# A change to a kernel

A Trainium2 kernel in raw Bass. Each change is traced through the code before it is run; then its result is given, and at the end why.

## The inputs

The reference program's inputs, by name, type and shape:

~~~text
L0_attn_a_x: float32 [8, 256, 128]
L0_attn_a_W_in: float32 [128, 512]
L0_attn_a_conv_w: float32 [256, 1, 4]
L0_attn_a_conv_b: float32 [256]
L0_attn_a_W_x: float32 [256, 96]
L0_attn_a_W_dt: float32 [64, 256]
L0_attn_a_b_dt: float32 [256]
L0_attn_a_W_out: float32 [256, 128]
L0_attn_a_A_log: float32 [256, 16]
L0_attn_a_D: float32 [256]
L0_attn_b_A_log: float32 [64]
L0_attn_b_B: float32 [64, 128]
L0_attn_b_C: float32 [128, 64]
L0_attn_b_D: float32 [128]
L0_attn_b_delta: float32 [128]
L0_attn_b_gamma: float32 [128]
L0_attn_b_beta: float32 [128]
L0_attn_b_freq_align: float32 [128]
L0_attn_b_reward: float32 [128]
L0_ffn_gate_W: float32 [8, 128]
L0_ffn_gate_b: float32 [8]
L0_ffn_wi_W: float32 [512, 128]
L0_ffn_wi_b: float32 [512]
L0_ffn_wo_W: float32 [128, 512]
L0_ffn_wo_b: float32 [128]
L0_ffn_lora_A: float32 [8, 4, 128]
L0_ffn_lora_B: float32 [8, 512, 4]
L1_attn_a_w_qkv: float32 [384, 128]
L1_attn_a_w_out: float32 [128, 128]
L1_attn_a_b_out: float32 [128]
L1_attn_b_Wq: float32 [128, 128]
L1_attn_b_bq: float32 [128]
L1_attn_b_Wk: float32 [128, 128]
L1_attn_b_Wv: float32 [128, 128]
L1_attn_b_bv: float32 [128]
L1_attn_b_Wo: float32 [128, 128]
L1_attn_b_bo: float32 [128]
L1_ffn_Wqkv: float32 [384, 128]
L1_ffn_bqkv: float32 [384]
L1_ffn_Wo: float32 [128, 128]
L1_ffn_bo: float32 [128]
L1_ffn_g1: float32 [128]
L1_ffn_be1: float32 [128]
L1_ffn_g2: float32 [128]
L1_ffn_be2: float32 [128]
L1_ffn_Wg: float32 [8, 128]
L1_ffn_W1: float32 [8, 128, 512]
L1_ffn_b1: float32 [8, 512]
L1_ffn_W2: float32 [8, 512, 128]
L1_ffn_b2: float32 [8, 128]
~~~

## The kernel

This version passes the check below. Parts that the changes do not touch are left out, as marked.

~~~python
from contextlib import ExitStack
import concourse.bass as bass
import numpy as np
from concourse import mybir
ALU = mybir.AluOpType
ACT = mybir.ActivationFunctionType
AX = mybir.AxisListType
F32 = mybir.dt.float32
BF16 = mybir.dt.bfloat16
P = 128
BATCH, SEQ, DIM = 8, 256, 128
TOK = BATCH * SEQ
TILES = TOK // P
BANK = 512
GROUPS = TOK // BANK
GT = TILES // GROUPS
EPS = 1e-5
CONV = 4
PAD = CONV - 1
DIN, NST, DTR = 256, 16, 64
CH = DIN // P
HALVES = 2
HB = BATCH // HALVES
HT = TOK // HALVES
LNST = 64
TOEPLITZ_LOADS = 8
FF, FT = 512, 4
EXP, RANK = 8, 4
ER = EXP * RANK
HEADS, HD = 16, 8
# ... lines 31 to 34 left out
NPG = SEQ // PG
SORTED = (TOK + EXP * (P - 1)) // P
# ... lines 37 to 40 left out
    def sb(name, shape, dt=F32):
        return ctx.enter_context(nc.sbuf_tensor(name, shape, dt))
    m.x = sb("x_res", [P, TILES, DIM])
    m.xn = sb("x_norm", [P, TILES, DIM])
    m.xt = sb("x_norm_t", [P, BATCH, PAD + SEQ])
    m.ident = sb("ident", [P, P])
    m.identb = sb("identb", [P, P], BF16)
    m.stats = sb("ln_stats", [P, TILES, 6])
    m.mv = sb("ln_mean_var", [P, TILES, 2])
    m.ve = sb("ln_var_eps", [P, TILES])
    m.rstd = sb("ln_rstd", [P, TILES])
# ... lines 52 to 54 left out
    m.ones = sb("ones_row", [P, P])
    m.ps = ctx.enter_context(nc.psum_tensor("psum", [P, 8, BANK], F32))
    return m
def sems(nc, ctx, names, prefix=""):
    held = {n: ctx.enter_context(nc.semaphore(prefix + n)) for n in names.split()}
    def clear():
        for h in held.values():
            nc.gpsimd.sem_clear(h)
    ctx.callback(clear)
    return held
# ... lines 65 to 86 left out
    def sb(name, shape, dt=F32):
        return ctx.enter_context(nc.sbuf_tensor(name, shape, dt))
# ... lines 89 to 122 left out
    w.before = late("sort_before", P)
# ... lines 124 to 126 left out
    w.m_rows = rows_late("m_rows", 5, DIM)
# ... lines 128 to 139 left out
def setup(nc, m, ctx, dram):
# ... lines 141 to 146 left out
    m.kernel_dram = kernel_dram = nc.dram_tensor("kernel_scratch", (DIM, 2 * P), F32, kind="Internal").ap()
    with ExitStack() as own:
        def sb(name, shape, dt=F32):
            return own.enter_context(nc.sbuf_tensor(name, shape, dt))
# ... lines 151 to 218 left out
def group_stats(nc, dve, m, src, g, step):
    tiles = slice(g * GT, (g + 1) * GT)
    for t in range(g * GT, (g + 1) * GT):
        ins = nc.vector.bn_stats(m.stats[:, t, :], src[:, t, :])
    ins.then_inc(step, 1)
    dve.wait_ge(step, 3 * g + 1)
    for t in range(g * GT, (g + 1) * GT):
        ins = nc.vector.bn_aggr(m.mv[:, t, :], m.stats[:, t, :])
    ins.then_inc(step, 1)
    dve.wait_ge(step, 3 * g + 2)
    nc.vector.tensor_scalar(m.nmean[:, tiles], m.mv[:, tiles, 0], -1.0, None, ALU.mult)
    nc.vector.tensor_scalar(m.ve[:, tiles], m.mv[:, tiles, 1], EPS, None, ALU.add).then_inc(step, 1)
def group_power(nc, pool, m, g, step, power):
    tiles = slice(g * GT, (g + 1) * GT)
    pool.wait_ge(step, 3 * g + 3)
    nc.gpsimd.tensor_tensor(m.rstd[:, tiles], m.ve[:, tiles], m.mhalf[:, tiles], ALU.pow).then_inc(power, 1)
def group_scale(nc, dve, m, y, g, power, done):
    dve.wait_ge(power, g + 1)
    for t in range(g * GT, (g + 1) * GT):
        ins = nc.vector.tensor_scalar(y[:, t, :], y[:, t, :], m.mv[:, t, 0:1], m.rstd[:, t:t + 1], ALU.subtract, ALU.mult)
    ins.then_inc(done, 1)
def group_shift(nc, pool, m, g, power, shift):
    tiles = slice(g * GT, (g + 1) * GT)
# ... lines 242 to 246 left out
        ins = nc.scalar.activation(dst[:, t, :], src[:, t, :], ACT.Identity, scale=m.rstd[:, t:t + 1],
                                   bias=m.shift[:, t:t + 1])
# ... lines 249 to 286 left out
def state_space(nc, m):
    w = m.w
    UNITS, SLOTS, ROWS_AHEAD = CH * NST, 4, 8
    with ExitStack() as own:
        def sb(name, shape, dt=F32):
            return own.enter_context(nc.sbuf_tensor(name, shape, dt))
# ... lines 293 to 314 left out
        ps = m.ps
# ... lines 316 to 558 left out
def lora_ffn(nc, m, name, prefetch=None):
    w = m.w
    with ExitStack() as own:
        def sb(n, shape, dt=F32):
            return own.enter_context(nc.sbuf_tensor(f"{name}_{n}", shape, dt))
        logits_t = sb("logits_t", [P, BANK])
# ... lines 565 to 569 left out
        order = sb("order", [P, EXP])
        h = sb("h", [P, 2, FT, BANK])
        k = sems(nc, own, "order g lc dc lt st hot ht dt hp h o x", f"{name}_")
        ps = m.ps
        DOWN, LOG, LOG_TOK, HOT = 0, 1, 2, 3
        hidden_banks = (4, 5, 6, 7, 2, 3)
        HB_N = len(hidden_banks)
# ... lines 577 to 595 left out
            def second(pe, g):
                pe.wait_ge(k["h"], FT * (g + 1))
                if g >= 2:
                    pe.wait_ge(k["x"], g - 1)
                for t in range(GT):
                    for f in range(FT):
                        ins = nc.tensor.matmul(ps[:, g % 2, t * P:(t + 1) * P], h[:, g % 2, f, t * P:(t + 1) * P],
                                               w.wo[:, f, :], start=(t == 0 and f == 0), stop=(f == FT - 1),
                                               skip_group_check=True)
                ins.then_inc(k["o"], 1)
# ... lines 606 to 697 left out
        src = bass.AP(m.kernel_dram.tensor, c * n * 2 * P, [[1, P], [2 * P, n], [1, P]])
# ... lines 699 to 702 left out
        def sb(name, shape, dt=F32):
            return own.enter_context(nc.sbuf_tensor(name, shape, dt))
# ... lines 705 to 708 left out
        yt = sb("lc_y_t", [P, 2, BANK])
# ... lines 710 to 712 left out
        ps = m.ps
# ... lines 714 to 816 left out
def attention(nc, m, name, dram, a, rope):
    JS, GS = 4, HEADS // 4
    KT = SEQ // P
    PARTS, STACKS, SLOTS = 3, 3, 3
# ... lines 821 to 824 left out
    LAG, HALF = 5, HEADS // 2
    STEPS = BATCH * JS
    VJ = 2 * GS * 32 + 16
    SCALE = float(HD) ** -0.5
# ... lines 829 to 835 left out
    order = []
# ... lines 837 to 843 left out
    with ExitStack() as own:
        def sb(n, shape, dt=F32):
            return own.enter_context(nc.sbuf_tensor(f"{name}_{n}", shape, dt))
# ... lines 847 to 855 left out
        zero = sb("zero", [P, KT, HEADS])
# ... lines 857 to 864 left out
        put, got = (k["put0"], k["put1"]), (k["got0"], k["got1"], k["got2"])
        q_dram = nc.dram_tensor(f"{name}_q_parts", (2, PARTS, HD, HEADS, SEQ), BF16, kind="Internal").ap()
        k_dram = nc.dram_tensor(f"{name}_k_parts", (2, PARTS, PARTS, HD, HEADS, SEQ), BF16, kind="Internal").ap()
        ps = m.ps
# ... lines 869 to 882 left out
        def pe_project(pe, b, ws, done):
            for n, wt in enumerate(ws):
                ins = nc.tensor.matmul(misc[:, n * SEQ:(n + 1) * SEQ], wt[:], m.xt[:, b, PAD:], start=(n == 0), stop=True,
                                       skip_group_check=True)
# ... lines 887 to 900 left out
        def pe_sq(pe, s, i):
# ... lines 902 to 906 left out
            for c in range(2):
                bank = ps[:, slot(unit) + c, :].rearrange("p (g t) -> p g t", g=2)
                if MASKED:
                    lo, hi = first_key[i], key_end[i]
                    nc.tensor.matmul(bank[:, :, lo:hi], m.identb[:], a.mask_q[:, i:i + 1, lo:hi].to_broadcast([P, 2, hi - lo]),
                                     start=True, stop=False, skip_group_check=True)
                for g in range(2):
                    h = GS * j + 2 * c + g
                    ins = nc.tensor.matmul(bank[:, g, 0:key_end[i]], q_stack[0:MAXROW, r, h, i * P:(i + 1) * P],
                                           k_stack[0:MAXROW, r, h, 0:key_end[i]], start=(g == 0 and not MASKED), stop=True,
                                           skip_group_check=True)
# ... lines 918 to 924 left out
        def pe_st(pe, s, i):
# ... lines 926 to 930 left out
            lo = query_lo[i]
            for c in range(2):
                bank = ps[:, slot(unit) + c, :].rearrange("p (g t) -> p g t", g=2)
                if MASKED:
                    hi = end_query[i]
# ... lines 936 to 942 left out
        def pe_pv(pe, s, i):
# ... lines 944 to 949 left out
            lo, region = query_lo[i], (j // 2) * SEQ
            for g in range(GS):
                first = 2 * GS * 32 * (j % 2) + 32 * (GS * (j // 2) + g)
                ins = nc.tensor.matmul(ps[32 * g:32 * g + 32, OB, region + lo:region + SEQ], v[:, b % 2, i, first:first + 32],
                                       e[:, s % 2, i, g, lo:], start=(j == 0 and i == 0), stop=(i == KT - 1),
                                       skip_group_check=True)
# ... lines 956 to 974 left out
        with nc.Block() as block:
# ... lines 976 to 1022 left out
            def _(pe):
# ... lines 1024 to 1030 left out
                for t in range(STEPS + LAG + JS):
                    w, j, st = t // JS, t % JS, t - LAG
# ... lines 1033 to 1076 left out
            def _(dve):
# ... lines 1078 to 1082 left out
                def split_max(b, half):
                    done, heads = k[f"ms{half}"], slice(half * HALF, (half + 1) * HALF)
                    src, rest, dst = mx[:, :, heads], res[:, :, heads], split[:, half]
# ... lines 1086 to 1107 left out
                def add(b):
                    dve.wait_ge(k["out"], b + 1)
                    dve.wait_ge(k["bias"], 1)
                    xs = m.x[:, 2 * b:2 * b + 2, :]
# ... lines 1112 to 1151 left out
            def _(act):
                def evacuate(b, n):
                    done, evacuated = ((k["qp"], k["qe"]), (k["kp"], k["ke"]))[n]
# ... lines 1155 to 1164 left out
                    if n == 0:
                        nc.scalar.activation(qk[:, b % 2, n, :], misc[:, 0:SEQ], ACT.Identity,
                                             bias=a.bq[:, 0:1]).then_inc(evacuated, 1)
                    else:
                        nc.scalar.activation(qk[:, b % 2, n, :], misc[:, 0:SEQ], ACT.Copy).then_inc(evacuated, 1)
                def exponent(s, i):
                    unit, lo = ("st", s, i), query_lo[i]
# ... lines 1172 to 1202 left out
                for t in range(STEPS + LAG + JS):
                    w, j, st = t // JS, t % JS, t - LAG
# ... lines 1205 to 1280 left out
def batch_attention(nc, m, name, prefetch=None):
    w = m.w
    SCALE = float(MHD) ** -0.5
    with ExitStack() as own:
        def sb(n, shape, dt=F32):
            return own.enter_context(nc.sbuf_tensor(f"{name}_{n}", shape, dt))
# ... lines 1287 to 1300 left out
        ps = m.ps
# ... lines 1302 to 1310 left out
        def pool_x(pool, g, r):
            if not (isinstance(g, int) and g <= 1):
                pool.wait_ge(k["vp"], g - 1)
            nc.gpsimd.tensor_copy(xg[:, r, :].rearrange("p (b t) -> p b t", b=BATCH), cols(m.xt[:, :, PAD:], g))\
                .then_inc(k["xc"], 1)
# ... lines 1316 to 1320 left out
        def pe_scores(pe, g, r):
# ... lines 1322 to 1327 left out
            nc.tensor.matmul(ps[:, SC + r, :], qg[:, r, :], keys, start=False, stop=True,
                             skip_group_check=True).then_inc(k["sc"], 1)
# ... lines 1330 to 1344 left out
        def pe_step(pe, g, r, last=False):
            if not last:
                pe_scores(pe, g + 1, 1 - r)
            if not (isinstance(g, int) and g == 0):
                pe_turn(pe, g - 1, 1 - r)
                pe_v(pe, g - 1, 1 - r)
            if not (isinstance(g, int) and g <= 1):
                pe_pv(pe, g - 2, r)
# ... lines 1353 to 1366 left out
        def dve_step(dve, g, r, last):
            if not last:
                dve_max(dve, g + 1, 1 - r)
            dve_norm(dve, g, r)
        def act_exp(act, g, r):
# ... lines 1372 to 1374 left out
            for h in range(MH):
                ins = nc.scalar.activation(pr[:, r, h, :], ps[:, SC + r, h * P:(h + 1) * P], ACT.Exp,
                                           bias=nb[:, r, h:h + 1], scale=SCALE, accum_out=sums[:, r, h:h + 1])
# ... lines 1378 to 1389 left out
        def act_out(act, g, r):
            act.wait_ge(k["pv"], g + 1)
            act.wait_ge(k["qe"], 2 * GROUPS)
            nc.scalar.activation(cols(ot, g), ps[:, OT + r, 0:P].rearrange("p (b t) -> p b t", b=BATCH), ACT.Identity,
                                 bias=w.m_bqkv[:, 2:3]).then_inc(k["oe"], 1)
        def act_step(act, g, r, last=False):
            if not last:
                act_exp(act, g + 1, 1 - r)
            if not (isinstance(g, int) and g == 0):
                act_turn(act, g - 1, 1 - r)
                act_v(act, g - 1, 1 - r)
            if not (isinstance(g, int) and g <= 1):
                act_out(act, g - 2, r)
        LOOPS = (NPG - 4) // 2
        with nc.Block() as block:
# ... lines 1405 to 1468 left out
            def _(act):
                for g in range(GROUPS):
                    act.wait_ge(k["qp"], g + 1)
                    nc.scalar.activation(qt[:, 2 * g:2 * g + 2, :], ps[:, g, :].rearrange("p (b t) -> p b t", b=2),
                                         ACT.Identity, bias=w.m_bqkv[:, 0:1]).then_inc(k["qe"], 1)
                act.wait_ge(k["kb"], 1)
                for g in range(GROUPS // 2):
                    act.wait_ge(k["qp"], GROUPS + g + 1)
                    for h in range(MH):
                        ins = nc.scalar.activation(km[:, h, 2 * g:2 * g + 2, :],
                                                   ps[:, 4 + g, :].rearrange("p (b t) -> p b t", b=2), ACT.Identity,
                                                   bias=kb[:, h:h + 1], scale=w.head_rows[:, h:h + 1])
# ... lines 1481 to 1483 left out
                act_step(act, 0, 0)
                act_step(act, 1, 1)
                with act.Fori(0, LOOPS) as i:
                    act_step(act, i * 2 + 2, 0)
                    act_step(act, i * 2 + 3, 1)
                act_step(act, NPG - 2, 0)
                act_step(act, NPG - 1, 1, last=True)
                act_turn(act, NPG - 1, 1)
                act_v(act, NPG - 1, 1)
                act_out(act, NPG - 2, 0)
                act_out(act, NPG - 1, 1)
                for g in range(GROUPS):
                    act.wait_ge(k["yt"], g + 1)
                    nc.scalar.activation(m.xt[:, 2 * g:2 * g + 2, PAD:],
                                         ps[:, 4 + g, :].rearrange("p (b t) -> p b t", b=2), ACT.Identity,
                                         scale=w.m_gb[:, 0:1], bias=w.m_gb[:, 1:2])
            @block.gpsimd
            def _(pool):
# ... lines 1502 to 1504 left out
                pool_x(pool, 0, 0)
                pool_q(pool, 2, 0)
                pool_x(pool, 1, 1)
                with pool.Fori(0, LOOPS) as i:
                    pool_q(pool, i * 2 + 3, 1)
                    pool_x(pool, i * 2 + 2, 0)
                    pool_q(pool, i * 2 + 4, 0)
                    pool_x(pool, i * 2 + 3, 1)
                pool_q(pool, NPG - 1, 1)
                pool_x(pool, NPG - 2, 0)
                pool_x(pool, NPG - 1, 1)
                nc.gpsimd.tensor_tensor(y[:], y[:], w.m_rows[:, 0:1, :].to_broadcast([P, TILES, DIM]),
                                        ALU.add).then_inc(k["rs"], 1)
                for g in range(GROUPS):
                    group_power(nc, pool, m, g, k["st"], k["pw"])
def load_experts(nc, m, ctx, dram):
    def sb(name, shape, dt=F32):
        return ctx.enter_context(nc.sbuf_tensor(name, shape, dt))
    e = m.experts = Net()
    e.w1 = sb("e_w1", [P, EXP, FF])
# ... lines 1525 to 1539 stand in the diff
        BR = EXP * (FF + DIM) // P
        logits_t = sb("logits_t", [P, BANK])
        logits = sb("logits", [P, TILES, EXP])
        best = sb("best", [P, TILES])
        hot = sb("hot", [P, TILES, EXP])
        order = sb("order", [P, EXP])
        total = sb("total", [P, EXP, TILES])
        upto = sb("upto", [P, EXP, TILES])
        over = sb("over", [P, EXP, TILES])
        need = sb("need", [P, EXP])
        end = sb("end", [P, EXP])
        at = sb("at", [P, EXP, TILES])
        place = sb("place", [P, TILES, EXP])
        rank = sb("rank", [P, TILES])
        row = sb("row", [P, TILES], mybir.dt.uint32)
# ... lines 1555 to 1660 stand in the diff
                if first:
# ... lines 1662 to 1683 stand in the diff
                        tiles = slice(g * GT, (g + 1) * GT)
                        sp.wait_ge(k["formed"], g + 1)
                        sp.dma_start(by_token[:, tiles, :], m.x[:, tiles, :]).then_inc(k["out"], 16)
# ... lines 1687 to 1700 stand in the diff
                nc.tensor.matmul(ps[:, 7, P:2 * P], m.ones[:], choices, start=False, stop=True,
                                 skip_group_check=True).then_inc(k["cnt"], 1)
                pe.wait_ge(e.loaded, 32)
# ... lines 1704 to 1733 stand in the diff
                nc.vector.tensor_copy(logits[:].rearrange("p (g c) e -> p c g e", c=GT),
                                      ps[:, 6, :].rearrange("p (c g e) -> p c g e", c=GT, e=32)[:, :, :, 0:EXP])\
                    .then_inc(k["st"], 1)
                pick_first(nc, dve, k["st"], 1, k["order"], logits, best, hot, order)
                dve.wait_ge(k["cnt"], 1)
                before_p = ps[:, 7, 0:P].rearrange("p (t e) -> p t e", e=EXP)
                in_tile = ps[:, 7, P:2 * P].rearrange("p (t e) -> p e t", e=EXP)
                nc.vector.tensor_copy(total[:], in_tile).then_inc(k["sorted"], 1)
                dve.wait_ge(k["sorted"], 1)
                nc.vector.tensor_tensor_scan(upto[:].rearrange("p e t -> p (e t)"), w.sort_not_first[:],
                                             total[:].rearrange("p e t -> p (e t)"), 0.0, ALU.mult, ALU.add)\
                    .then_inc(k["sorted"], 1)
                dve.wait_ge(k["sorted"], 2)
                nc.vector.tensor_tensor(over[:], upto[:, :, TILES - 1:TILES].to_broadcast([P, EXP, TILES]),
                                        w.sort_multiples[:].rearrange("p (a t) -> p a t", a=1)
                                        .to_broadcast([P, EXP, TILES]), ALU.is_gt).then_inc(k["sorted"], 1)
                nc.vector.tensor_tensor(at[:], upto[:], total[:], ALU.subtract).then_inc(k["sorted"], 1)
                dve.wait_ge(k["sorted"], 3)
                nc.vector.tensor_reduce(need[:], over[:], AX.X, ALU.add).then_inc(k["sorted"], 1)
                dve.wait_ge(k["sorted"], 5)
                nc.vector.tensor_tensor_scan(end[:], m.ones[:, 0:EXP], need[:], 0.0, ALU.mult, ALU.add)\
                    .then_inc(k["sorted"], 1)
                dve.wait_ge(k["sorted"], 6)
                nc.vector.tensor_tensor(need[:], end[:], need[:], ALU.subtract).then_inc(k["sorted"], 1)
                dve.wait_ge(k["sorted"], 7)
                nc.vector.scalar_tensor_tensor(out=at[:], in0=need[:].rearrange("p (e a) -> p e a", a=1)
                                               .to_broadcast([P, EXP, TILES]), scalar=float(P), in1=at[:],
                                               op0=ALU.mult, op1=ALU.add).then_inc(k["sorted"], 1)
                dve.wait_ge(k["sorted"], 8)
                nc.vector.tensor_tensor(place[:], at[:].rearrange("p e t -> p t e"), before_p, ALU.add)\
                    .then_inc(k["sorted"], 1)
                dve.wait_ge(k["sorted"], 9)
                nc.vector.tensor_tensor(place[:], place[:], hot[:], ALU.mult).then_inc(k["sorted"], 1)
                dve.wait_ge(k["sorted"], 10)
                nc.vector.tensor_reduce(rank[:], place[:], AX.X, ALU.add).then_inc(k["sorted"], 1)
                dve.wait_ge(k["sorted"], 11)
                nc.vector.tensor_copy(row[:], rank[:]).then_inc(k["sorted"], 1)
                nc.vector.tensor_tensor(passed[:], end[0:1, :].rearrange("p (a e) -> p a e", a=1)
                                        .to_broadcast([1, SORTED, EXP]),
                                        w.sort_tiles[0:1, :].rearrange("p (t a) -> p t a", a=1)
                                        .to_broadcast([1, SORTED, EXP]), ALU.is_le).then_inc(k["sorted"], 1)
                dve.wait_ge(k["sorted"], 13)
                nc.vector.tensor_reduce(idf[:], passed[:], AX.X, ALU.add).then_inc(k["sorted"], 1)
                dve.wait_ge(k["sorted"], 14)
                nc.vector.tensor_scalar(ids[:], idf[:], float(EXP - 1), None, ALU.min).then_inc(k["ids"], 1)
                if first:
                    dve.wait_ge(k["bl"], 16)
                    nc.vector.tensor_copy(bias_parts[:, 0, :], bias_rows[:]).then_inc(k["bz"], 1)
                    dve.wait_ge(k["bz"], 1)
                    nc.vector.tensor_tensor(bias_rest[:], bias_rows[:], bias_parts[:, 0, :], ALU.subtract)\
                        .then_inc(k["bz"], 1)
                    dve.wait_ge(k["bz"], 2)
                    nc.vector.tensor_copy(bias_parts[:, 1, :], bias_rest[:]).then_inc(k["bz"], 1)
# ... lines 1787 to 1818 stand in the diff
            @block.gpsimd
            def _(pool):
                nc.gpsimd.iota(order[:], [[-1, EXP]], base=EXP, channel_multiplier=0,
# ... lines 1822 to 1860 stand in the diff
        setup(nc, m, ctx, dram)
        layernorm(nc, m, "ln0")
        state_space(nc, m)
        with ExitStack() as conv:
            m.toeplitz = conv.enter_context(nc.sbuf_tensor("toeplitz", [P, DIM, P], F32))
            layernorm(nc, m, "ln1")
            lora_ffn(nc, m, "f1", prefetch=lambda sp: load_toeplitz(sp, m))
            layernorm(nc, m, "ln2", transposed=False)
            long_conv(nc, m)
        layernorm(nc, m, "ln3")
        lora_ffn(nc, m, "f2")
        layernorm(nc, m, "ln4")
        attention(nc, m, "at1", dram, m.w.a1, True)
        layernorm(nc, m, "ln5")
        batch_attention(nc, m, "ba1", prefetch=load_experts(nc, m, ctx, dram))
# ... lines 1876 to 1881 left out
def lay_out(inputs):
# ... lines 1883 to 1887 left out
    d = {
# ... lines 1889 to 1904 left out
        "gate": np.concatenate([g["L0_ffn_lora_A"].reshape(ER, DIM).T, g["L0_ffn_gate_W"].T,
                                np.zeros((DIM, 32 - EXP), np.float32)], axis=1),
# ... lines 1907 to 1918 left out
    half = (np.arange(0, HD, 2, dtype=np.float32) / np.float32(HD)).astype(np.float32)
# ... lines 1920 to 1961 left out
def kernel(**inputs):
# ... lines 1963 to 1966 left out
    for name, a in lay_out(inputs).items():
        arrays[f"in_{name}_dram"] = a
        dram[name] = nc.dram_tensor(f"in_{name}_dram", a.shape, mybir.dt.from_np(a.dtype), kind="ExternalInput").ap()
# ... lines 1970 to 1972 left out
~~~

## The check

Each version is built for the chip and then run in the instruction-level simulator with its race detector on. The run must end, and the outputs must be finite and agree with the reference within bounds. A version can fail by a data race, a semaphore race, a deadlock, NaN or inf, wrong values, a read of memory that it has not written, or a refusal by the build. The simulator fills memory that was never written with NaN and refuses most reads of bytes that still belong to an earlier tile.

## Change 1, to the kernel above

~~~diff
--- before.py
+++ after.py
@@ -1525,15 +1525,18 @@
     e.w2 = sb("e_w2", [P, EXP, FT, DIM])
     e.bias = sb("e_bias", [3, EXP * (FF + DIM)], BF16)
     e.ones = sb("e_ones", [3, P], BF16)
+    e.zeros = sb("e_zeros", [P, DIM + 1])
     e.loaded = ctx.enter_context(nc.semaphore("experts_loaded"))
-    e.sorted_in = nc.dram_tensor("sorted_in", (SORTED * P, DIM), F32, kind="Internal").ap()
-    e.sorted_out = nc.dram_tensor("sorted_out", (SORTED * P, DIM), F32, kind="Internal").ap()
+    e.cleared = ctx.enter_context(nc.semaphore("experts_cleared"))
+    e.sorted_in = nc.dram_tensor("sorted_in", (SORTED * P, DIM + 1), F32, kind="Internal").ap()
+    e.by_token = nc.dram_tensor("by_token", (TOK + SORTED * P, DIM), F32, kind="Internal").ap()
     def prefetch(sp):
         sp.dma_start(e.w1[:], dram["m_w1"]).then_inc(e.loaded, 16)
         sp.dma_start(e.w2[:], dram["m_w2"]).then_inc(e.loaded, 16)
     return prefetch
 def experts(nc, m, name, dram, first, out=None):
     w, e = m.w, m.experts
+    OUTS, AHEAD = 4, 3
     with ExitStack() as own:
         def sb(n, shape, dt=F32):
             return own.enter_context(nc.sbuf_tensor(f"{name}_{n}", shape, dt))
@@ -1555,106 +1558,25 @@
         passed = sb("passed", [1, SORTED, EXP])
         idf = sb("tile_expert_f", [1, SORTED])
         ids = sb("tile_expert", [1, SORTED], mybir.dt.int32)
-        zeros = sb("zeros", [P, DIM])
+        unused = sb("unused_rows", [P, SORTED])
+        home_f = sb("home_f", [P, SORTED])
+        home = sb("home", [P, SORTED], mybir.dt.uint32)
         bias_rows = sb("bias_rows", [BR, P])
         bias_rest = sb("bias_rest", [BR, P])
         bias_parts = sb("bias_parts", [BR, 3, P], BF16)
-        xs = sb("x_sorted", [P, SORTED, DIM])
-        xl = sb("x_tile", [P, 2, DIM])
+        y = sb("y_and_token", [P, TILES, DIM + 1])
+        xs = sb("x_sorted", [P, SORTED, DIM + 1])
         xt = sb("x_tile_t", [P, 2, P])
-        h = sb("h", [P, 2, FF])
         ht = sb("h_t", [P, 2, FT, P])
-        o = sb("o", [P, 2, DIM])
-        moe = sb("moe", [P, TILES, DIM])
-        y = m.xn
-        k = sems(nc, own, "zero cleared bl bz bc order gl lc lg st cnt sorted ids put got got_rest sl xp xc hid rl tp hc od oc even odd "
-                          "f0 f1 f2 f3 gb sum nn pw sc g2 formed out", f"{name}_")
-        stored, fetched = (k["even"], k["odd"]), [k[f"f{g}"] for g in range(GROUPS)]
+        o = sb("o", [P, OUTS, DIM])
+        moe = m.xn
+        k = sems(nc, own, "zero bl bz bc order tokens gl lc lg yt yc st cnt sorted ids put got0 got1 hf home xp xc hid rl od oc "
+                          "o0 o1 o2 o3 f0 f1 f2 f3 sum nn pw cn formed out", f"{name}_")
+        scattered, fetched = [k[f"o{r}"] for r in range(OUTS)], [k[f"f{g}"] for g in range(GROUPS)]
+        got = ((k["got0"], 0, AHEAD), (k["got1"], AHEAD, SORTED))
         ps = m.ps
-        XT, HID, HT, OUT = 0, 2, 4, 6
-        def expert_of(i):
-            at_i = ids[0:1, i:i + 1] if isinstance(i, int) else ids[0:1, bass.ds(i, 1)]
-            return nc.values_load(at_i, engines=[mybir.EngineType.PE], min_val=0, max_val=EXP - 1)
-        def pe_turn_x(pe, i, r):
-            if not (isinstance(i, int) and i <= 1):
-                pe.wait_ge(k["xc"], i - 1)
-            pe.wait_ge(k["sl"], i + 1)
-            nc.tensor.transpose(ps[:, XT + r, 0:P], xl[:, r, :], m.ident[:]).then_inc(k["xp"], 1)
-        def pe_hidden(pe, i, r):
-            ex = expert_of(i)
-            if not (isinstance(i, int) and i <= 1):
-                pe.wait_ge(k["rl"], i - 1)
-            pe.wait_ge(k["xc"], i + 1)
-            nc.tensor.matmul(ps[:, HID + r, :], e.ones[:], e.bias[:, bass.ds(ex * FF, FF)], start=True, stop=False,
-                             skip_group_check=True)
-            nc.tensor.matmul(ps[:, HID + r, :], xt[:, r, :], e.w1[:, bass.ds(ex, 1), :].rearrange("p a f -> p (a f)"),
-                             start=False, stop=True, skip_group_check=True).then_inc(k["hid"], 1)
-        def pe_turn_h(pe, i, r):
-            if not (isinstance(i, int) and i <= 1):
-                pe.wait_ge(k["hc"], i - 1)
-            pe.wait_ge(k["rl"], i + 1)
-            for f in range(FT):
-                ins = nc.tensor.transpose(ps[:, HT + r, f * P:(f + 1) * P], h[:, r, f * P:(f + 1) * P], m.ident[:])
-            ins.then_inc(k["tp"], 1)
-        def pe_second(pe, i, r):
-            ex = expert_of(i)
-            if not (isinstance(i, int) and i <= 1):
-                pe.wait_ge(k["oc"], i - 1)
-            pe.wait_ge(k["hc"], i + 1)
-            nc.tensor.matmul(ps[:, OUT + r, 0:DIM], e.ones[:], e.bias[:, bass.ds(ex * DIM + EXP * FF, DIM)], start=True,
-                             stop=False, skip_group_check=True)
-            for f in range(FT):
-                ins = nc.tensor.matmul(ps[:, OUT + r, 0:DIM], ht[:, r, f, :],
-                                       e.w2[:, bass.ds(ex, 1), f, :].rearrange("p a d -> p (a d)"), start=False,
-                                       stop=(f == FT - 1), skip_group_check=True)
-            ins.then_inc(k["od"], 1)
-        def pe_step(pe, i, r):
-            if not (isinstance(i, int) and i >= SORTED - 1):
-                pe_hidden(pe, i + 1, 1 - r)
-            if not (isinstance(i, int) and i == 0):
-                pe_second(pe, i - 1, 1 - r)
-            if not (isinstance(i, int) and i >= SORTED - 2):
-                pe_turn_x(pe, i + 2, r)
-            pe_turn_h(pe, i, r)
-        def dve_x(dve, i, r):
-            dve.wait_ge(k["xp"], i + 1)
-            if not (isinstance(i, int) and i <= 1):
-                dve.wait_ge(k["hid"], i - 1)
-            nc.vector.tensor_copy(xt[:, r, :], ps[:, XT + r, 0:P]).then_inc(k["xc"], 1)
-        def dve_h(dve, i, r):
-            dve.wait_ge(k["tp"], i + 1)
-            if not (isinstance(i, int) and i <= 1):
-                dve.wait_ge(k["od"], i - 1)
-            nc.vector.tensor_copy(ht[:, r].rearrange("p f t -> p (f t)"), ps[:, HT + r, :]).then_inc(k["hc"], 1)
-        def dve_step(dve, i, r):
-            if not (isinstance(i, int) and i >= SORTED - 2):
-                dve_x(dve, i + 2, r)
-            dve_h(dve, i, r)
-        def act_relu(act, i, r):
-            act.wait_ge(k["hid"], i + 1)
-            if not (isinstance(i, int) and i <= 1):
-                act.wait_ge(k["tp"], i - 1)
-            nc.scalar.activation(h[:, r, :], ps[:, HID + r, :], ACT.Relu).then_inc(k["rl"], 1)
-        def act_out(act, i, r, turn):
-            act.wait_ge(k["od"], i + 1)
-            if not (isinstance(turn, int) and turn == 0):
-                act.wait_ge(stored[r], turn * 16)
-            nc.scalar.activation(o[:, r, :], ps[:, OUT + r, 0:DIM], ACT.Copy).then_inc(k["oc"], 1)
-        def act_step(act, i, r, half):
-            if not (isinstance(i, int) and i >= SORTED - 1):
-                act_relu(act, i + 1, 1 - r)
-            if not (isinstance(i, int) and i == 0):
-                act_out(act, i - 1, 1 - r, half if r else half - 1)
-        def pool_x(pool, i, r):
-            if not (isinstance(i, int) and i <= 1):
-                pool.wait_ge(k["xp"], i - 1)
-            src = xs[:, i, :] if isinstance(i, int) else xs[:, bass.ds(i, 1), :].rearrange("p a d -> p (a d)")
-            nc.gpsimd.tensor_copy(xl[:, r, :], src).then_inc(k["sl"], 1)
-        def sp_store(sp, i, r):
-            sp.wait_ge(k["oc"], i + 1)
-            dst = e.sorted_out[bass.ds(i * P, P), :] if not isinstance(i, int) else e.sorted_out[i * P:(i + 1) * P, :]
-            sp.dma_start(dst, o[:, r, :]).then_inc(stored[r], 16)
-        LOOPS = (SORTED - 5) // 2
+        XT, HID, OUT = 0, 2, 4
+        summed = ps[:, 0:GROUPS, :].rearrange("p g (c d) -> p (g c) d", c=GT)
         with nc.Block() as block:
             @block.sync
             def _(sp):
@@ -1662,22 +1584,26 @@
                     sp.dma_start(bias_rows[:], dram["m_bias"]).then_inc(k["bl"], 16)
                     sp.wait_ge(k["zero"], 1)
                     sp.dma_start(e.sorted_in.rearrange("(n p) d -> p n d", p=P),
-                                 zeros[:].rearrange("p (a d) -> p a d", a=1).to_broadcast([P, SORTED, DIM]))\
-                        .then_inc(k["cleared"], 16)
+                                 e.zeros[:].rearrange("p (a d) -> p a d", a=1).to_broadcast([P, SORTED, DIM + 1]))\
+                        .then_inc(e.cleared, 16)
                     sp.wait_ge(k["bz"], 4)
                     for c in range(3):
                         sp.dma_start(e.bias[c:c + 1, :], bias_parts[:, c, :]).then_inc(k["bc"], 16)
                 sp.wait_ge(k["put"], 16 * TILES)
                 by_tile = e.sorted_in.rearrange("(n p) d -> p n d", p=P)
-                sp.dma_start(xs[:, 0:3, :], by_tile[:, 0:3, :]).then_inc(k["got"], 16)
-                sp.dma_start(xs[:, 3:, :], by_tile[:, 3:, :]).then_inc(k["got_rest"], 16)
-                for i in range(3):
-                    sp_store(sp, i, i % 2)
-                with sp.Fori(0, LOOPS) as i:
-                    sp_store(sp, i * 2 + 3, 1)
-                    sp_store(sp, i * 2 + 4, 0)
-                sp_store(sp, SORTED - 2, 1)
-                sp_store(sp, SORTED - 1, 0)
+                for done, lo, hi in got:
+                    sp.dma_start(xs[:, lo:hi, :], by_tile[:, lo:hi, :]).then_inc(done, 16)
+                if first:
+                    for done, lo, hi in got:
+                        sp.wait_ge(done, 16)
+                    sp.dma_start(by_tile, e.zeros[:].rearrange("p (a d) -> p a d", a=1)
+                                 .to_broadcast([P, SORTED, DIM + 1])).then_inc(e.cleared, 16)
+                for r in range(OUTS):
+                    sp.wait_ge(scattered[r], 16 * len(range(r, SORTED, OUTS)))
+                token_rows = e.by_token[0:TOK, :].rearrange("(t p) d -> p t d", p=P)
+                for g in range(GROUPS):
+                    tiles = slice(g * GT, (g + 1) * GT)
+                    sp.dma_start(moe[:, tiles, :], token_rows[:, tiles, :]).then_inc(fetched[g], 16)
                 if out is not None:
                     by_token = out.rearrange("b (h p) d -> p (b h) d", p=P)
                     for g in range(GROUPS):
@@ -1687,14 +1613,53 @@
                     sp.wait_ge(k["out"], 16 * GROUPS)
             @block.tensor
             def _(pe):
+                def turn_x(i):
+                    if i < AHEAD:
+                        pe.wait_ge(k["got0"], 16)
+                    else:
+                        pe.wait_ge(k["got1"], 16)
+                    if i >= 2:
+                        pe.wait_ge(k["xc"], i - 1)
+                    else:
+                        pe.wait_ge(k["yc"], GROUPS)
+                    nc.tensor.transpose(ps[:, XT + i % 2, 0:P], xs[:, i, 0:DIM], m.ident[:]).then_inc(k["xp"], 1)
+                def hidden(i, ex):
+                    pe.wait_ge(k["xc"], i + 1)
+                    if i >= 2:
+                        pe.wait_ge(k["rl"], i - 1)
+                    for f in range(FT):
+                        bank = ps[:, HID + i % 2, f * P:(f + 1) * P]
+                        nc.tensor.matmul(bank, e.bias[:, bass.ds(ex * FF + f * P, P)], e.ones[:], start=(f == 0), stop=False,
+                                         skip_group_check=True)
+                        ins = nc.tensor.matmul(bank, e.w1[:, bass.ds(ex, 1), f * P:(f + 1) * P].rearrange("p a f -> p (a f)"),
+                                               xt[:, i % 2, :], start=False, stop=True, skip_group_check=True)
+                    ins.then_inc(k["hid"], 1)
+                def second(i, ex):
+                    pe.wait_ge(k["rl"], i + 1)
+                    if i >= 2:
+                        pe.wait_ge(k["oc"], i - 1)
+                    nc.tensor.matmul(ps[:, OUT + i % 2, 0:DIM], e.ones[:], e.bias[:, bass.ds(ex * DIM + EXP * FF, DIM)],
+                                     start=True, stop=False, skip_group_check=True)
+                    for f in range(FT):
+                        ins = nc.tensor.matmul(ps[:, OUT + i % 2, 0:DIM], ht[:, i % 2, f, :],
+                                               e.w2[:, bass.ds(ex, 1), f, :].rearrange("p a d -> p (a d)"), start=False,
+                                               stop=(f == FT - 1), skip_group_check=True)
+                    ins.then_inc(k["od"], 1)
                 for g in range(GROUPS):
                     ins = nc.tensor.matmul(ps[32 * g:32 * g + 32, 5, :], w.m_gate[:], m.xt[:, 2 * g:2 * g + 2, PAD:],
                                            start=True, stop=True, skip_group_check=True)
                 ins.then_inc(k["gl"], 1)
-                pe.wait_ge(k["lc"], 1)
-                for c in range(GT):
-                    ins = nc.tensor.transpose(ps[:, 6, c * P:(c + 1) * P], logits_t[:, c * P:(c + 1) * P], m.ident[:])
-                ins.then_inc(k["lg"], 1)
+                for g in range(GROUPS):
+                    if g == 2:
+                        pe.wait_ge(k["lc"], 1)
+                        for c in range(GT):
+                            ins = nc.tensor.transpose(ps[:, 6, c * P:(c + 1) * P], logits_t[:, c * P:(c + 1) * P], m.ident[:])
+                        ins.then_inc(k["lg"], 1)
+                    for c in range(GT):
+                        t = g * GT + c
+                        start = PAD + (t % 2) * P
+                        ins = nc.tensor.transpose(ps[:, g, c * P:(c + 1) * P], m.xt[:, t // 2, start:start + P], m.ident[:])
+                    ins.then_inc(k["yt"], 1)
                 pe.wait_ge(k["st"], 6)
                 choices = hot[:].rearrange("p t e -> p (t e)")
                 nc.tensor.matmul(ps[:, 7, 0:P], w.before[:], choices, start=True, stop=True)
@@ -1704,30 +1669,43 @@
                 if first:
                     pe.wait_ge(k["bc"], 48)
                 pe.wait_ge(k["ids"], 1)
-                pe_turn_x(pe, 0, 0)
-                pe_turn_x(pe, 1, 1)
-                pe_hidden(pe, 0, 0)
-                for i in range(3):
-                    pe_step(pe, i, i % 2)
-                with pe.Fori(0, LOOPS) as i:
-                    pe_step(pe, i * 2 + 3, 1)
-                    pe_step(pe, i * 2 + 4, 0)
-                pe_step(pe, SORTED - 2, 1)
-                pe_step(pe, SORTED - 1, 0)
-                pe_second(pe, SORTED - 1, 0)
+                def expert_of(i):
+                    return nc.values_load(ids[0:1, i:i + 1], engines=[mybir.EngineType.PE], min_val=0, max_val=EXP - 1)
+                turn_x(0)
+                turn_x(1)
+                of = [expert_of(0)]
+                hidden(0, of[0])
+                for i in range(SORTED):
+                    if i + 2 < SORTED:
+                        turn_x(i + 2)
+                    if i + 1 < SORTED:
+                        of.append(expert_of(i + 1))
+                        hidden(i + 1, of[i + 1])
+                    second(i, of[i])
+                pe.wait_ge(k["xc"], SORTED)
+                pe.wait_ge(k["rl"], SORTED)
+                for g in range(GROUPS):
+                    tiles = slice(g * GT, (g + 1) * GT)
+                    nc.tensor.matmul(ps[:, g, :], m.ident[:], y[:, tiles, 0:DIM], start=True, stop=False, skip_group_check=True)
+                for g in range(GROUPS):
+                    tiles = slice(g * GT, (g + 1) * GT)
+                    pe.wait_ge(fetched[g], 16)
+                    nc.tensor.matmul(ps[:, g, :], m.ident[:], moe[:, tiles, :], start=False, stop=True,
+                                     skip_group_check=True).then_inc(k["sum"], 1)
             @block.scalar
             def _(act):
                 act.wait_ge(k["gl"], 1)
                 nc.scalar.activation(logits_t[:], ps[:, 5, :], ACT.Copy).then_inc(k["lc"], 1)
-                act_relu(act, 0, 0)
-                for i in range(3):
-                    act_step(act, i, i % 2, i // 2)
-                with act.Fori(0, LOOPS) as i:
-                    act_step(act, i * 2 + 3, 1, i + 1)
-                    act_step(act, i * 2 + 4, 0, i + 2)
-                act_step(act, SORTED - 2, 1, SORTED // 2 - 1)
-                act_step(act, SORTED - 1, 0, SORTED // 2)
-                act_out(act, SORTED - 1, 0, SORTED // 2)
+                for g in range(GROUPS):
+                    act.wait_ge(k["yt"], g + 1)
+                    nc.scalar.activation(y[:, g * GT:(g + 1) * GT, 0:DIM], ps[:, g, :].rearrange("p (c d) -> p c d", c=GT),
+                                         ACT.Copy).then_inc(k["yc"], 1)
+                for i in range(SORTED):
+                    act.wait_ge(k["hid"], i + 1)
+                    if i >= 2:
+                        act.wait_ge(k["od"], i - 1)
+                    nc.scalar.activation(ht[:, i % 2].rearrange("p f t -> p (f t)"), ps[:, HID + i % 2, :],
+                                         ACT.Relu).then_inc(k["rl"], 1)
             @block.vector
             def _(dve):
                 dve.wait_ge(k["lg"], 1)
@@ -1787,32 +1765,50 @@
                     dve.wait_ge(k["bz"], 3)
                     nc.vector.tensor_tensor(bias_parts[:, 2, :], bias_rest[:], bias_parts[:, 1, :], ALU.subtract)\
                         .then_inc(k["bz"], 1)
-                dve_x(dve, 0, 0)
-                dve_x(dve, 1, 1)
-                for i in range(3):
-                    dve_step(dve, i, i % 2)
-                with dve.Fori(0, LOOPS) as i:
-                    dve_step(dve, i * 2 + 3, 1)
-                    dve_step(dve, i * 2 + 4, 0)
-                dve_step(dve, SORTED - 2, 1)
-                dve_step(dve, SORTED - 1, 0)
                 dve.wait_ge(k["order"], 2)
+                def copy_x(i):
+                    dve.wait_ge(k["xp"], i + 1)
+                    if i >= 2:
+                        dve.wait_ge(k["hid"], i - 1)
+                    nc.vector.tensor_copy(xt[:, i % 2, :], ps[:, XT + i % 2, 0:P]).then_inc(k["xc"], 1)
+                def home_rows(n):
+                    done, lo, hi = got[n]
+                    dve.wait_ge(done, 16)
+                    token = xs[:, lo:hi, DIM]
+                    nc.vector.scalar_tensor_tensor(out=home_f[:, lo:hi], in0=token, scalar=0.0, in1=unused[:, lo:hi],
+                                                   op0=ALU.is_equal, op1=ALU.mult).then_inc(k["hf"], 1)
+                    dve.wait_ge(k["hf"], 2 * n + 1)
+                    nc.vector.scalar_tensor_tensor(out=home_f[:, lo:hi], in0=token, scalar=-1.0, in1=home_f[:, lo:hi],
+                                                   op0=ALU.add, op1=ALU.add).then_inc(k["hf"], 1)
+                    dve.wait_ge(k["hf"], 2 * n + 2)
+                    nc.vector.tensor_copy(home[:, lo:hi], home_f[:, lo:hi]).then_inc(k["home"], 1)
+                copy_x(0)
+                copy_x(1)
+                home_rows(0)
+                for i in range(SORTED):
+                    if i + 2 < SORTED:
+                        copy_x(i + 2)
+                    if i == 0:
+                        home_rows(1)
+                    dve.wait_ge(k["od"], i + 1)
+                    if i >= OUTS:
+                        dve.wait_ge(scattered[i % OUTS], 16 * (i // OUTS))
+                    nc.vector.tensor_copy(o[:, i % OUTS, :], ps[:, OUT + i % 2, 0:DIM]).then_inc(k["oc"], 1)
                 def finish(g):
-                    tiles = slice(g * GT, (g + 1) * GT)
-                    group_scale(nc, dve, m, y, g, k["pw"], k["sc"])
-                    dve.wait_ge(k["sc"], g + 1)
-                    nc.vector.tensor_tensor(y[:, tiles, :], y[:, tiles, :], w.m_rows[:, 3:4, :]
-                                            .to_broadcast([P, GT, DIM]), ALU.mult).then_inc(k["g2"], 1)
-                    dve.wait_ge(k["g2"], g + 1)
-                    nc.vector.tensor_tensor(m.x[:, tiles, :], m.x[:, tiles, :], y[:, tiles, :], ALU.add)\
-                        .then_inc(k["formed"], 1)
-                for g in range(GROUPS):
-                    dve.wait_ge(fetched[g], 16 * GT)
-                    tiles = slice(g * GT, (g + 1) * GT)
-                    nc.vector.tensor_tensor(y[:, tiles, :], y[:, tiles, :], moe[:, tiles, :], ALU.add)\
-                        .then_inc(k["sum"], 1)
+                    dve.wait_ge(k["pw"], g + 1)
+                    for t in range(g * GT, (g + 1) * GT):
+                        ins = nc.vector.scalar_tensor_tensor(out=moe[:, t, :], in0=summed[:, t, :], scalar=m.mv[:, t, 0:1],
+                                                             in1=w.m_rows[:, 3, :], op0=ALU.subtract, op1=ALU.mult)
+                    ins.then_inc(k["cn"], 1)
+                    dve.wait_ge(k["cn"], g + 1)
+                    for t in range(g * GT, (g + 1) * GT):
+                        ins = nc.vector.scalar_tensor_tensor(out=m.x[:, t, :], in0=moe[:, t, :], scalar=m.rstd[:, t:t + 1],
+                                                             in1=m.x[:, t, :], op0=ALU.mult, op1=ALU.add)
+                    ins.then_inc(k["formed"], 1)
+                dve.wait_ge(k["order"], 3)
+                for g in range(GROUPS):
                     dve.wait_ge(k["sum"], g + 1)
-                    group_stats(nc, dve, m, y, g, k["nn"])
+                    group_stats(nc, dve, m, summed, g, k["nn"])
                     if g:
                         finish(g - 1)
                 finish(GROUPS - 1)
@@ -1822,39 +1818,34 @@
                                allow_small_or_imprecise_dtypes=True).then_inc(k["order"], 1)
                 if first:
                     nc.gpsimd.memset(e.ones[:], 1.0)
-                    nc.gpsimd.memset(zeros[:], 0.0).then_inc(k["zero"], 1)
-                nc.gpsimd.tensor_tensor(y[:], y[:], w.m_rows[:, 1:2, :].to_broadcast([P, TILES, DIM]),
-                                        ALU.mult).then_inc(k["gb"], 1)
-                pool.wait_ge(k["gb"], 1)
-                nc.gpsimd.tensor_tensor(y[:], y[:], w.m_rows[:, 2:3, :].to_broadcast([P, TILES, DIM]),
-                                        ALU.add).then_inc(k["gb"], 1)
-                if first:
-                    pool.wait_ge(k["cleared"], 16)
-                pool.wait_ge(k["gb"], 2)
+                    nc.gpsimd.memset(e.zeros[:], 0.0).then_inc(k["zero"], 1)
+                nc.gpsimd.iota(y[:, :, DIM], [[P, TILES]], base=1, channel_multiplier=1,
+                               allow_small_or_imprecise_dtypes=True).then_inc(k["tokens"], 1)
+                nc.gpsimd.iota(unused[:], [[P, SORTED]], base=TOK + 1, channel_multiplier=1,
+                               allow_small_or_imprecise_dtypes=True).then_inc(k["order"], 1)
+                pool.wait_ge(e.cleared, 16 if first else 32)
+                pool.wait_ge(k["tokens"], 1)
+                pool.wait_ge(k["yc"], GROUPS)
                 pool.wait_ge(k["sorted"], 12)
                 for t in range(TILES):
                     nc.gpsimd.indirect_dma_start(e.sorted_in, bass.IndirectOffsetOnAxis(ap=row[:, t:t + 1], axis=0),
                                                  y[:, t, :], None).then_inc(k["put"], 16)
-                pool.wait_ge(k["got"], 16)
-                pool_x(pool, 0, 0)
-                pool_x(pool, 1, 1)
-                pool_x(pool, 2, 0)
-                pool.wait_ge(k["got_rest"], 16)
-                with pool.Fori(0, LOOPS + 1) as i:
-                    pool_x(pool, i * 2 + 3, 1)
-                    pool_x(pool, i * 2 + 4, 0)
-                nc.gpsimd.tensor_tensor(m.x[:], m.x[:], w.m_rows[:, 4:5, :].to_broadcast([P, TILES, DIM]),
-                                        ALU.add).then_inc(k["order"], 1)
-                pool.wait_ge(stored[0], 16 * ((SORTED + 1) // 2))
-                pool.wait_ge(stored[1], 16 * (SORTED // 2))
-                for g in range(GROUPS):
-                    for t in range(g * GT, (g + 1) * GT):
-                        nc.gpsimd.indirect_dma_start(moe[:, t, :], None, e.sorted_out,
-                                                     bass.IndirectOffsetOnAxis(ap=row[:, t:t + 1], axis=0))\
-                            .then_inc(fetched[g], 16)
-                    if g:
-                        group_power(nc, pool, m, g - 1, k["nn"], k["pw"])
-                group_power(nc, pool, m, GROUPS - 1, k["nn"], k["pw"])
+                for i in range(SORTED):
+                    if i == 0:
+                        pool.wait_ge(k["home"], 1)
+                    if i == AHEAD:
+                        pool.wait_ge(k["home"], 2)
+                    pool.wait_ge(k["oc"], i + 1)
+                    nc.gpsimd.indirect_dma_start(e.by_token, bass.IndirectOffsetOnAxis(ap=home[:, i:i + 1], axis=0),
+                                                 o[:, i % OUTS, :], None).then_inc(scattered[i % OUTS], 16)
+                    if i % 4 == 3 and i // 4 < GROUPS:
+                        tiles = slice(i // 4 * GT, (i // 4 + 1) * GT)
+                        ins = nc.gpsimd.tensor_tensor(m.x[:, tiles, :], m.x[:, tiles, :], w.m_rows[:, 4:5, :]
+                                                      .to_broadcast([P, GT, DIM]), ALU.add)
+                        if i // 4 == GROUPS - 1:
+                            ins.then_inc(k["order"], 1)
+                for g in range(GROUPS):
+                    group_power(nc, pool, m, g, k["nn"], k["pw"])
 def network(nc, dram, out):
     with ExitStack() as ctx:
         m = open_memory(nc, ctx)
~~~

### Trace

**Step 1. The diff in order.**
- `load_experts`: adds `e.zeros` [P, 129] and the semaphore `e.cleared`. `sorted_in` becomes 129 wide, and `by_token` (TOK + SORTED*P rows) replaces `sorted_out`.
- Buffers: adds `unused`, `home_f`, `home`, `y` [P,16,129] and `o` with 4 slots. `moe` becomes `m.xn`; `xl`, `h` and `zeros` go. The semaphore list changes, and XT, HID, OUT = 0, 2, 4.
- SP: first clear, fetch `got0`/`got1`, second clear, waits on `o0..o3`, four plain loads into `moe`.
- PE: hidden layer produced already transposed, y transposes into banks 0..3, unrolled loop, identity sums in banks 0..3.
- ACT: evacuates y, then Relu straight into `ht`.
- DVE: `copy_x`, `home_rows`, copy to `o`, new `finish`.
- Pool: iotas, first scatter, per-tile scatter, `m.x` adds, powers.

**Step 2. Constants.** TILES = 16, GROUPS = 4, GT = 4. SORTED = (2048 + 8*127)//128 = 3064//128 = 23. `sorted_in` has 2944 rows and `by_token` has 4992.

**Step 3. Are scatter destinations right and unique?** The token column is `base=1, channel_multiplier=1, [[P, TILES]]`, giving 1 + p + 128t. A padding row stays 0 from the clear. `home_f = (token == 0) * unused`, then `token - 1 + home_f`. A used row gives 128t + p. A padding row gives 2049 + 128n + p - 1 = 2048 + 128n + p, at most 4991. All are in range, distinct, and exact in fp32. Each token is scattered once, so rows 0..2047 are all written before `token_rows` is read.

**Step 4. Clearing `sorted_in`.** In the first call SP waits `zero` 1, clears, and increments `e.cleared` to 16, which Pool awaits before the scatter. The second clear follows `put` 256 and the waits on both `got` semaphores. Can it meet the first wait of 16? No: `put` comes only after Pool passed that wait. The second call waits for 32, so stale rows of the other routing cannot survive. `e.zeros` belongs to `ctx`, so it outlives the clear that may still be in flight when the first block ends.

**Step 5. y.** PE writes bank g with transposes of `m.xt[:, t // 2, PAD + (t % 2) * P ...]`, and ACT copies after `yt` g+1. The old path was `m.xn` times row 1 plus row 2. The printed tail of `batch_attention` writes `m.xt` with scale and bias `m_gb`, which fits the same quantity. The contents of these parameters and the lines calling `experts` are left out. Columns 0:DIM come from ACT, column DIM from Pool's iota. Pool waits `tokens` 1 and `yc` 4 before the scatter. Bank 5 is read by ACT before `lc`; bank 6 is written after `lc`. Neither overlaps banks 0..3.

**Step 6. Banks entering the loop.** `turn_x(0)` and `turn_x(1)` wait `yc` 4, so banks 0..3 are free. `hidden(0)` in bank 2 follows on the same queue. `second(1)` reuses bank 5, whose only reader finished at `lc`.

**Step 7. Hidden math and flags.** Chunk f gets a bias matmul, [3,128] by ones [3,128], then w1 chunk by `xt`. Only f=0 has `start=True`. The Trainium skill's "PSUM — Partial Sum Buffer" says a start clears the bits of the whole bank and a matmul without it overwrites where the bit is clear. Chunks 1..3 therefore overwrite with the bias and then add. The result has FF on partitions and tokens on columns, which is what `ht[:, i % 2, f, :]` needs as stationary operand. The highest bias index is 7*512 + 384 + 128 = 4096, inside 5120. A dynamic address on the stationary side is new for w1 and for the bf16 bias; the Trainium skill states no ban.

**Step 8. Loop by hand.**
- i=0: PE does `turn_x(2)` (`got0`, `xc` 1), `hidden(1)` (`xc` 2), `second(0)` (`rl` 1). DVE does copies 0 and 1, home 0, copy 2 (`hid` 1), home 1 (`got1`), then `od` 1. None needs a later item.
- i=10: `turn_x(12)` waits `xc` 11, so tile 10 has left bank 0. `hidden(11)` waits `rl` 10, so tile 9 has left bank 3. `second(10)` waits `oc` 9, so tile 8 has left bank 4. DVE's copy to `o[2]` waits `o2` at 32, meaning scatters 2 and 6. Relu 10 waits `od` 9, which frees `ht` slot 0. `copy_x(12)` waits `hid` 11, which frees `xt` slot 0.
- i=22: no further `turn_x`; `second(22)` waits `rl` 23 and `oc` 21, both reached.
- Could two scatters on one `o` semaphore be in flight together? The next copy into that slot waits for the earlier full count, and Pool waits `oc` before the scatter, so no.
- SP awaits 6, 6, 6, 5 scatters, 23 in all.

**Step 9. `order`.** Pool increments at the first iota, at `unused`, and at the add of i=15. DVE waits 2 before `home_rows` and 3 before touching `m.x`. Adds run at i = 3, 7, 11, 15, one group each, and cover all 16 tiles. The last add's completion count follows the earlier ones, since each core runs them in order and all cores join for completion.

**Step 10. Removed waits.** `gb` guarded the two multiplications on y, which are gone. `sl`, `tp` and `hc` guarded removed buffers. `stored` is replaced by `scattered`, which SP awaits before the loads and DVE before it reuses a slot of `o`.

**Step 11. The sums.** PE waits `xc` 23 and `rl` 23, so DVE and ACT have left banks 0..3. Four starts write y, then each moe matmul after `fetched[g]` adds on set bits. DVE reads bank g only after `sum` g+1, while PE is at another bank. `summed` merges g (step 512) and c (step 128) evenly. `finish` has one PSUM input, an SBUF scalar and an SBUF row. It overwrites `moe` only after PE read that group, since `pw` follows `nn`, which follows `sum`. The second instruction waits `cn` g+1. Power for group 0 needs only its own statistics, so no cycle forms.

**Step 12. Does an operand break a rule?** Pool touches SBUF only. PSUM writes by DVE or ACT do not occur here. The moving operand y[:, tiles, 0:DIM] has 512 elements with row step 129, of the same rank as the gate matmul's `m.xt` operand.

**Step 13. Space and registers.** Within `experts`, -512 -1024 -4096 +1024 -8192 +8256 +92 +276 = -4176 bytes, and `e.zeros` adds 516, so it shrinks by 3660. `batch_attention` gains the 516 bytes; its total cannot be formed. The 23 unrolled `values_load` results are live for two tiles at most; how registers are assigned is not shown.

**Step 14. Weighing.** No printed wait is missing and no count is off. The riskiest new access is the second clear of `sorted_in`, closed by `pool.wait_ge(e.cleared, 16 if first else 32)`. The remaining risk is a refusal by the build over registers, dynamic stationary operands or the 516 bytes. The forecast is a pass.

Verdict before the run: it passes the check (chance of passing: 80 in 100).

### Result

The version was refused by the build.

~~~text
AssertionError: a register-held lhsT / LDWEIGHTS address is not supported with float32 operands
  line 1867, in network: experts(nc, m, "ex1", dram, True)
  line 1614, in experts: @block.tensor
  line 1677, in _: hidden(0, of[0])
  line 1634, in hidden: ins = nc.tensor.matmul(bank, e.w1[:, bass.ds(ex, 1), f * P:(f + 1) * P].rearrange("p a f -> p (a f)"),
~~~

## Trying a fix

The build names the second matmul of `hidden(0, of[0])`. Its stationary operand is `e.w1[:, bass.ds(ex, 1), ...]`: float32, at an address that the loaded expert number sets. Before the change `e.w1` was the moving operand; the change swapped the sides to get the hidden layer transposed. Step 7 noticed the dynamic address but found no ban. The bias matmul in front of it also has a register-held stationary operand, yet it is bf16 and was passed; `second` keeps `e.w2` moving. A repair can give this matmul's stationary operand a fixed address. ACT can copy the chosen expert's 512 columns into one of two fixed slots. `moe` is idle until SP's loads, so its first eight tiles serve without new space. The copy must wait for `e.loaded` and `ids`, PE for the copy, and slot reuse for `hid`.

~~~diff
--- before.py
+++ after.py
@@ -1572,5 +1572,5 @@
         moe = m.xn
         k = sems(nc, own, "zero bl bz bc order tokens gl lc lg yt yc st cnt sorted ids put got0 got1 hf home xp xc hid rl od oc "
-                          "o0 o1 o2 o3 f0 f1 f2 f3 sum nn pw cn formed out", f"{name}_")
+                          "ws o0 o1 o2 o3 f0 f1 f2 f3 sum nn pw cn formed out", f"{name}_")
         scattered, fetched = [k[f"o{r}"] for r in range(OUTS)], [k[f"f{g}"] for g in range(GROUPS)]
         got = ((k["got0"], 0, AHEAD), (k["got1"], AHEAD, SORTED))
@@ -1626,4 +1626,5 @@
                 def hidden(i, ex):
                     pe.wait_ge(k["xc"], i + 1)
+                    pe.wait_ge(k["ws"], i + 1)
                     if i >= 2:
                         pe.wait_ge(k["rl"], i - 1)
@@ -1632,5 +1633,5 @@
                         nc.tensor.matmul(bank, e.bias[:, bass.ds(ex * FF + f * P, P)], e.ones[:], start=(f == 0), stop=False,
                                          skip_group_check=True)
-                        ins = nc.tensor.matmul(bank, e.w1[:, bass.ds(ex, 1), f * P:(f + 1) * P].rearrange("p a f -> p (a f)"),
+                        ins = nc.tensor.matmul(bank, moe[:, FT * (i % 2) + f, :],
                                                xt[:, i % 2, :], start=False, stop=True, skip_group_check=True)
                     ins.then_inc(k["hid"], 1)
@@ -1701,4 +1702,15 @@
                     nc.scalar.activation(y[:, g * GT:(g + 1) * GT, 0:DIM], ps[:, g, :].rearrange("p (c d) -> p c d", c=GT),
                                          ACT.Copy).then_inc(k["yc"], 1)
+                act.wait_ge(e.loaded, 32)
+                act.wait_ge(k["ids"], 1)
+                def stage(i):
+                    ex = nc.values_load(ids[0:1, i:i + 1], engines=[mybir.EngineType.Activation], min_val=0,
+                                        max_val=EXP - 1)
+                    lo = FT * (i % 2)
+                    nc.scalar.activation(moe[:, lo:lo + FT, :].rearrange("p f t -> p (f t)"),
+                                         e.w1[:, bass.ds(ex, 1), :].rearrange("p a f -> p (a f)"),
+                                         ACT.Copy).then_inc(k["ws"], 1)
+                stage(0)
+                stage(1)
                 for i in range(SORTED):
                     act.wait_ge(k["hid"], i + 1)
@@ -1707,4 +1719,6 @@
                     nc.scalar.activation(ht[:, i % 2].rearrange("p f t -> p (f t)"), ps[:, HID + i % 2, :],
                                          ACT.Relu).then_inc(k["rl"], 1)
+                    if i + 2 < SORTED:
+                        stage(i + 2)
             @block.vector
             def _(dve):
~~~

The float32 stationary operand now has a fixed address. `stage(i + 2)` follows the wait for `hid` i+1, so `hidden(i)` has left its slot; `hidden(i + 1)` needs only a copy made after relu i-1, so no cycle forms. SP's loads into `moe` follow all scatters and thus every hidden matmul. The risks left are ACT's value loads, registers on PE and ACT, the bf16 operand and space in `batch_attention`. They are moderate. Chance of passing: 72 in 100.

The patched version passed the check.

The build now accepts the kernel, and the run ended with results in bounds and no race reported; the patched version was not run on a chip. The patch cures the fault for the check: the float32 stationary operand has a fixed address, and the hidden layer still comes out transposed. In exchange ACT makes 23 copies per call and loads the expert number for each: two before the first Relu, the other 21 each between one Relu and the next.

## Why change 1 failed

The rule comes from the message: the builder does not accept a register-held `lhsT` address when the operands are float32. `e.w1 = sb("e_w1", [P, EXP, FF])` is float32 through the default `dt=F32`.

Before the change `pe_hidden` kept `xt[:, r, :]` stationary at a static address and let the w1 slice be the moving operand, so no float32 `lhsT` there depended on a register.

On a chip. The build refuses this version, so no program exists and nothing reaches a chip.

On a chip. The build refuses this version, so no program exists and nothing reaches a chip.

The trace in hindsight. Step 7 met the deciding place: "A dynamic address on the stationary side is new for w1 and for the bf16 bias". It treated the two operands alike, although one is float32 and the other BF16, and took having found no ban as permission. Step 12 asked whether an operand breaks a rule but never took up w1. Step 14 named "dynamic stationary operands" as a remaining risk and still forecast a pass.

The printed code showed the signs: `dt=F32` as the default for `e.w1`, and a passing version in which every float32 slice indexed by `ex` was the moving operand. Those signs raise the suspicion but do not prove a ban; the message states it.

Step 10 also misreads the old code: `gb` ordered an `ALU.mult` and an `ALU.add` on `y`, not two multiplications. Its line that `hc` guarded a removed buffer is only partly right: `hc` also told PE that `ht` was written, and `ht` remains, with `rl` now doing that work. The byte sum of step 13 and the scatter counts of step 8 recount correctly. The other build risks that step 14 named, registers and the 516 bytes, did not stop the patched version.

To carry over. When a change swaps the operands of a matmul, check for the new `lhsT` both whether its address is held in a register and whether its dtype is float32. This builder refuses the two together, while it let the BF16 `lhsT` with a register-held address by.
